# A change to a kernel

A Trainium2 kernel in raw Bass. Each change is traced through the code before it is run; then its result is given, and at the end why.

## The inputs

From the reference program:

~~~python
kernel_name = 'mk_pixart_seq_d4_seqx_r8_2be6e0'
~~~

The reference program's inputs, by name, type and shape:

~~~text
x: float32 [8, 56, 128]
ctx_1024: float32 [8, 1500, 128]
cond_1024: float32 [8, 128]
L0_xcond_Wq: float32 [128, 128]
L0_xcond_bq: float32 [128]
L0_xcond_Wkv: float32 [128, 256]
L0_xcond_bkv: float32 [256]
L0_xcond_Wp: float32 [128, 128]
L0_xcond_bp: float32 [128]
L0_xcond_Wss_q: float32 [128, 256]
L0_xcond_bss_q: float32 [256]
L0_xcond_Wss_kv: float32 [128, 256]
L0_xcond_bss_kv: float32 [256]
L1_xcond_ln_gamma: float32 [128]
L1_xcond_ln_beta: float32 [128]
L1_xcond_Wq: float32 [128, 128]
L1_xcond_Wk: float32 [128, 128]
L1_xcond_Wv: float32 [128, 128]
L1_xcond_router_W: float32 [384, 3]
L1_xcond_router_b: float32 [3]
L1_xcond_e_w1: float32 [3, 384, 256]
L1_xcond_e_b1: float32 [3, 256]
L1_xcond_e_w2: float32 [3, 256, 128]
L1_xcond_e_b2: float32 [3, 128]
L1_xcond_gate_w1: float32 [384, 128]
L1_xcond_gate_b1: float32 [128]
L1_xcond_gate_w2: float32 [128, 128]
L1_xcond_gate_b2: float32 [128]
L1_xcond_out_w: float32 [128, 128]
L1_xcond_out_b: float32 [128]
L2_xcond_W_mod: float32 [128, 768]
L2_xcond_b_mod: float32 [768]
L2_xcond_W_qkv: float32 [128, 384]
L2_xcond_b_qkv: float32 [384]
L2_xcond_W_proj: float32 [128, 128]
L2_xcond_b_proj: float32 [128]
L2_xcond_W_qc: float32 [128, 128]
L2_xcond_b_qc: float32 [128]
L2_xcond_W_kvc: float32 [128, 256]
L2_xcond_b_kvc: float32 [256]
L2_xcond_W_cproj: float32 [128, 128]
L2_xcond_b_cproj: float32 [128]
L2_xcond_W_mlp1: float32 [128, 512]
L2_xcond_b_mlp1: float32 [512]
L2_xcond_W_mlp2: float32 [512, 128]
L2_xcond_b_mlp2: float32 [128]
L3_xcond_adaln_w: float32 [128, 768]
L3_xcond_adaln_b: float32 [768]
L3_xcond_qkv_w: float32 [128, 384]
L3_xcond_qkv_b: float32 [384]
L3_xcond_sa_proj_w: float32 [128, 128]
L3_xcond_sa_proj_b: float32 [128]
L3_xcond_q_w: float32 [128, 128]
L3_xcond_q_b: float32 [128]
L3_xcond_kv_w: float32 [128, 256]
L3_xcond_kv_b: float32 [256]
L3_xcond_ca_proj_w: float32 [128, 128]
L3_xcond_ca_proj_b: float32 [128]
L3_xcond_fc1_w: float32 [128, 512]
L3_xcond_fc1_b: float32 [512]
L3_xcond_fc2_w: float32 [512, 128]
L3_xcond_fc2_b: float32 [128]
~~~

## The kernel

This version passes the check below. Parts that the changes do not touch are left out, as marked.

~~~python
from contextlib import ExitStack
import concourse.bass as bass
import numpy as np
from concourse import mybir
F32 = mybir.dt.float32
BF16 = mybir.dt.bfloat16
ALU = mybir.AluOpType
ACT = mybir.ActivationFunctionType
AX = mybir.AxisListType
B, LQ, D = 8, 56, 128
S = 1500
NH, HD = 16, 8
NT = B * LQ
NC = 12
CK = S // NC
KB = 500
NJ = S // KB
# ... lines 18 to 24 left out
SLOTS = [(0, 0), (0, 1), (0, 2), (1, 0), (1, 1), (2, 0)]
# ... lines 26 to 33 left out
E_N = 3
# ... lines 35 to 65 left out
MOD = {m[0]: n for n, m in enumerate(MODS)}
# ... lines 67 to 81 left out
ANCHORED = [*[("L1_router_W", e, "router_b", e) for e in range(E_N)], ("L1_gate_w1", 0, "L1_gate_b1", 0),
# ... lines 83 to 90 left out
REPLICA = 16 * len(SLOTS)
# ... lines 92 to 99 left out
class Ticks:
    def __init__(self, sem, names):
        assert len(set(names)) == len(names), [n for n in names if names.count(n) > 1]
        self.sem, self.names, self.at = sem, names, 0
    def done(self, ins, name):
        assert self.names[self.at] == name, (self.names[self.at], name)
        self.at += 1
        return ins.then_inc(self.sem, 1)
    def after(self, name):
        return self.names.index(name) + 1
class Periods:
    def __init__(self, sem, steps):
        self.sem, self.names, self.leads = sem, [n for n, _ in steps], [d for _, d in steps]
# ... lines 113 to 119 left out
    def done(self, ins, name):
        i = self.names.index(name)
        assert i >= self.at, name
        step = i + 1 - self.at
        assert self.has[self.leads[i]] and not any(self.has[d] for d in self.leads[self.at:i]), name
        self.at = i + 1
        if not any(self.has[d] for d in self.leads[i + 1:]):
            step += len(self.names) - i - 1
            self.at = len(self.names)
        return ins.then_inc(self.sem, step)
# ... lines 130 to 134 left out
    def after(self, name, n):
        return n * len(self.names) + self.place(name, 0)
def wait_steps(eng, n, *steps):
    last = {}
    for plan, name, d in steps:
        last[plan] = max(last.get(plan, -9999), plan.place(name, d))
# ... lines 141 to 149 left out
def later_periods(body, eng, after_first=None):
# ... lines 151 to 162 left out
def pixart_program(nc, ctx_nat, ctx_T, x_T, cond_T, weights, vectors, identity, out):
    ctx = ExitStack()
    with ctx:
# ... lines 166 to 169 left out
        def sem(name):
            return ctx.enter_context(nc.semaphore(name))
# ... lines 172 to 174 left out
        ident = sb("ident", [D, D])
        cond_sb = sb("cond_sb", [D, B])
# ... lines 177 to 179 left out
        mean_mat = sb("mean_mat", [D, D])
# ... lines 181 to 215 left out
        anchors = sb("anchors", [D, len(ANCHORED), B])
        score_ps = pb("score_ps", [D, 2, 2, 512])
        oacc_ps = pb("oacc_ps", [D, 512])
        ring_ps = pb("ring_ps", [D, RING, 512])
# ... lines 220 to 223 left out
        def vec(name, j=0, half=False):
            at = V_AT[name] + j
            return (vec_half if half else vec_sb)[:, at:at + 1]
# ... lines 227 to 236 left out
        def window(c):
            return D if c < NC - 1 else CK
# ... lines 239 to 242 left out
        def mod(name):
            return mod_sb[:, MOD[name], :].unsqueeze(2).broadcast_to([D, B, LQ])
# ... lines 245 to 248 left out
        minus_half_keys = sb("minus_half_keys", [CK, NC])
        eps_keys = sb("eps_keys", [CK, 2, NC])
        minus_one_keys = sb("minus_one_keys", [CK, NC])
        consts_ready = sem("constants_ready")
        settled = sem("settled")
        ev_t = T(6)
# ... lines 255 to 260 stand in the diff
            return slice(FIRST_ROW + slot, FIRST_ROW + slot + 15 * ROW_STEP + 1, ROW_STEP)
        def load_context(sp, to, n, loaded):
            sp.dma_start(to[0:NAT_SPLIT, :, :], ctx_nat[n, 0:NAT_SPLIT]).then_inc(loaded, 16)
            sp.dma_start(to[NAT_SPLIT:CK, :, :], ctx_nat[n, NAT_SPLIT:CK]).then_inc(loaded, 16)
        def stack_queries(sp, ready, stacked, parts=range(3)):
            for part in parts:
                ready(sp, part)
                for slot, (_, qpart) in enumerate(SLOTS):
                    if qpart == part:
                        sp.dma_start(qstack[slot_rows(slot), 0:PAIRS * B * QB]
                                     .rearrange("r (p k) -> r p k", p=PAIRS),
                                     qpart_sb[:, part, :, :, :].rearrange("r b e q -> r (b e q)"))\
                            .then_inc(stacked, 16)
        def stack_keys(sp, src, part, u, cols, stacked):
            for slot, (kpart, _) in enumerate(SLOTS):
                if kpart == part:
                    sp.dma_start(kstack[slot_rows(slot), u, :, cols], src[:, part, cols])\
                        .then_inc(stacked, 16)
        class Heads:
            def __init__(self, tag, wkey, wval, bkey, bval, hat, modulated=False):
                self.tag, self.wkey, self.wval, self.bkey, self.bval = tag, wkey, wval, bkey, bval
                self.hat, self.modulated = hat, modulated
# ... lines 283 to 326 left out
                for eng, order in self.orders.items():
                    for which in (False, True):
                        steps = [(n, lead(n)) for n in order if context(eng, n) == which]
                        kind = "context" if which else "attention"
                        self.plans[eng, which] = Periods(sem(f"{tag}_{eng}_{kind}_done"), steps) if steps else None
                self.loaded = [sem(f"{tag}_contextT_loaded{u}") for u in range(2)] if not hat else None
                self.nat_loaded = [sem(f"{tag}_context_loaded{u}") for u in range(2)] if hat else None
                self.stacked = [[sem(f"{tag}_keys_stacked{u}_columns{j}") for j in J] for u in range(2)]
# ... lines 335 to 356 left out
            def context_T(self, u):
                return ctxT_sb[:, :] if self.hat else nat_sb[:, u, :, :].rearrange("p c k -> p (c k)")[:, 0:S]
            def at(self, eng, name, d=0):
                return self.plans[eng, self.context(eng, name)], name, d
            def after(self, eng, name, n):
                plan = self.at(eng, name)[0]
                return plan.sem, plan.after(name, n)
            def done(self, eng, ins, name):
                self.at(eng, name)[0].done(ins, name)
# ... lines 366 to 393 left out
            def pe_step(self, pe):
                def emit(name, batch, prev, cur, nxt):
                    n, u, half = batch
                    free = self.ring_read(name) if name in self.bank else []
                    ps = ring_ps[:, self.bank[name], :] if name in self.bank else None
                    if name[0] == "T":
                        wait_steps(pe, n, self.at("pool", f"hat{name[1:]}"), *free)
# ... lines 401 to 404 left out
                    elif name[0] == "K":
                        j = int(name[1:])
                        if self.loaded and j == 0:
                            pe.wait_ge(self.loaded[u], 16 * (half + 1))
                        wait_steps(pe, n, *([self.at("act", f"T{j}")] if self.hat else []), *free)
# ... lines 410 to 423 left out
                    elif name[0] == "M":
                        j, p = (int(t) for t in name[1:].split("."))
                        if p == 0:
                            pe.wait_ge(self.stacked[u][j], REPLICA * (half + 1))
                        if name == self.mm[0]:
                            pe.wait_ge(self.qstacked, REPLICA)
# ... lines 430 to 433 left out
                    elif name[0] == "S":
# ... lines 435 to 438 left out
                        elif prev:
                            need.append(self.at("act", f"E{NC - 2 + c}", -1))
                        wait_steps(pe, n, *need)
                        for p in range(PAIRS):
                            at = (p % 4) * 2 * LQ
                            last = pe.matmul(score_ps[0:window(c), c % 2, p // 4, at:at + 2 * LQ],
                                             kstack[:, u, p, c * CK:c * CK + window(c)],
                                             queries(p, n), start=True, stop=True)
                    elif name[0] == "P":
# ... lines 448 to 451 left out
                        def attend(c, g, tile, at):
                            h0, nh = GROUPS[g]
                            return pe.matmul(oacc_ps[tile * GW:(tile + 1) * GW, at:at + nh * LQ],
                                             val_sb[0:CK, u, c, g * GW:(g + 1) * GW],
                                             prob_sb[0:CK, c % PROBS, h0 * LQ:(h0 + nh) * LQ],
                                             start=(c == 0 and g < 4), stop=(c >= NC - 2), skip_group_check=True)
                        for c in (2 * k, 2 * k + 1):
                            for g in range(4):
                                attend(c, g, g, 0)
                        for c in (2 * k, 2 * k + 1):
# ... lines 462 to 467 stand in the diff
                            pe.transpose(ps[0:LQ, 128 * i:128 * i + D], o_sb[:, i * LQ:(i + 1) * LQ], ident[:, :])
                        for i in (3, 4):
                            at = 384 + 64 * (i - 3)
# ... lines 471 to 476 stand in the diff
                    self.done("pe", last, name)
                return emit
            def act_step(self, act):
                def emit(name, batch, prev, cur, nxt):
                    n, u, half = batch
                    ps = ring_ps[:, self.bank[name], :] if name in self.bank else None
                    if name[0] == "T":
# ... lines 484 to 487 left out
                        if self.modulated:
                            ins = act.activation(dst, src, ACT.Identity,
                                                 bias=mod_sb[:, MOD["L0.shift_kv"], bass.ds(n, 1)],
# ... lines 491 to 493 left out
                    elif name[0] in "kK":
                        j = int(name[-1])
                        cols, src = slice(j * KB, (j + 1) * KB), ring_ps[:, self.bank[f"K{j}"], 0:KB]
                        if name[0] == "k":
                            act.wait_ge(*self.after("pe", f"K{j}", n))
                            if nxt:
                                act.wait_ge(self.stacked[1 - u][j], REPLICA * (half + 1 if u else half))
                                wait_steps(act, n, self.at("pool", f"k2.{j}", -1))
# ... lines 502 to 532 left out
            def dve_step(self, dve):
                def view(base, off, dims):
                    return bass.AP(tensor=base.tensor, offset=base.offset + off, ap=[list(base.ap[0])] + dims)
                def emit(name, batch, prev, cur, nxt):
                    n, u, half = batch
# ... lines 538 to 551 left out
                    elif name == "part1":
                        ins = dve.scalar_tensor_tensor(maxparts[:, :, 1], max1[:, :], -1.0, maxb[:, :],
# ... lines 554 to 567 left out
                    elif name == "norm0":
                        dve.wait_ge(*self.after("dve", "sum1", n))
                        ins = dve.tensor_tensor(view(on_sb[:, :], 0, [[8, 3], [24, 4], [1, 8]]),
                                                view(ps_ot, 0, [[136, 3], [GW, 4], [1, 8]]),
                                                view(osum_r[:, :], 0, [[1, 3], [3, 4], [0, 8]]), ALU.mult)
                    elif name == "norm1":
                        ins = dve.tensor_tensor(view(on_sb[:, :], 96, [[8, 2], [16, 2], [1, 8]]),
# ... lines 575 to 582 left out
            def pool_step(self, pool):
                def emit(name, batch, prev, cur, nxt):
                    n, u, half = batch
                    if name == "deps":
                        if nxt:
                            pool.wait_ge(*self.after("pool", f"hat{NJ - 1}", n - 1))
                        pool.wait_ge(stats_kept, STATS_AT[n] + 1 if self.modulated and isinstance(n, int) else B)
                        settle(pool)
                        ins = pool.tensor_tensor(norm_now[:, 2, :], ctx_mv[:, n, :, 1],
                                                 eps_keys[:, 0 if self.modulated else 1, :], ALU.add)
                    elif name == "dpow":
                        pool.wait_ge(*self.after("pool", "deps", n))
                        ins = pool.tensor_tensor(norm_now[:, 0, :], norm_now[:, 2, :], minus_half_keys[:, :], ALU.pow)
                    elif name == "norm":
                        settle(pool)
                        ins = pool.tensor_tensor(norm_now[:, 1, :], ctx_mv[:, n, :, 0], minus_one_keys[:, :], ALU.mult)
                    elif name[0:3] == "hat":
                        j = int(name[3:])
                        if j == 0:
                            pool.wait_ge(*self.after("pool", "norm", n))
                            pool.wait_ge(self.nat_loaded[u], NAT_DMAS * (half + 1))
                            if nxt:
                                pool.wait_ge(*self.after("pe", f"T{NJ - 1}", n - 1))
# ... lines 606 to 609 left out
                    else:
# ... lines 611 to 613 left out
                        if name[0] == "r":
                            pool.wait_ge(*self.after("act", f"K{j}", n))
                            ins = pool.tensor_tensor(rest, rest, part_sb[:, 0, cols], ALU.subtract)
# ... lines 617 to 620 left out
                        else:
                            pool.wait_ge(*self.after("pool", f"k1.{j}", n))
                            ins = pool.tensor_tensor(part_sb[:, 2, cols], rest, part_sb[:, 1, cols], ALU.subtract)
# ... lines 624 to 627 left out
            def first_context(self, eng, engine, third=None):
                only = None if third is None else lambda name: name[0] in ("T", "kK", "V")[third]
                self.first_part(eng, engine, only, third in (None, 0), third in (None, 2))
            def first_part(self, eng, engine, only, starts=False, ends=False):
                self.run(eng, engine, self.emitter(eng)(engine), None, None, None, (0, 0, 0), only, starts, ends)
            def clear_rows(self, pool, own_scores):
                pool.wait_ge(own_scores, B)
                pool.wait_ge(*self.after("pool", f"k2.{NJ - 1}", 0))
# ... lines 636 to 642 left out
            def load_T(self, sp, n, u):
                sp.dma_start(self.context_T(u), ctx_T[n]).then_inc(self.loaded[u], 16)
            def sync_batch(self, sp, before, this):
                n, u, half = this
                last = isinstance(n, int) and n == B - 1
                if before and not last:
                    if self.hat:
                        sp.wait_ge(*self.after("pool", f"hat{NJ - 1}", before[0]))
                        self.load_nat(sp, n + 1, 1 - u)
                    else:
                        sp.wait_ge(*self.after("pe", f"V{NJ - 1}", before[0]))
                        self.load_T(sp, n + 1, 1 - u)
                for j in range(NJ):
                    if not isinstance(n, int) or n >= 2:
                        sp.wait_ge(*self.after("pe", f"S{(j + 1) * CJ - 1}", n - 2))
                        settle(sp)
                    for part, (eng, name) in enumerate((("act", "k0"), ("pool", "k1"), ("pool", "k2"))):
                        sp.wait_ge(*self.after(eng, f"{name}.{j}", n))
                        stack_keys(sp, part_sb, part, u, slice(j * KB, (j + 1) * KB), self.stacked[u][j])
            def sync_load(self, sp):
                if self.hat:
# ... lines 664 to 675 left out
        class Own:
            def __init__(self, tag, wval, bval):
                self.wval, self.bval = wval, bval
                names = ("values_made", "values_in", "max_scores", "maxima", "max_parts", "shifts_turned", "shifts_in",
                         "scores", "probs", "attended", "sums", "normed", "turned", "finished", "rows_clear",
                         "shifts_placed", "queries_stacked", "keys_stacked")
# ... lines 682 to 692 stand in the diff
                pe.wait_ge(s["rows_clear"], 1)
                pe.wait_ge(s["queries_stacked"], REPLICA)
                pe.wait_ge(s["keys_stacked"], REPLICA)
                for k in range(B // 2):
                    pe.wait_ge(s["maxima"], k + 1)
                    for i in range(2):
                        n = 2 * k + i
                        for p in range(PAIRS):
# ... lines 701 to 706 stand in the diff
                    .then_inc(s["shifts_turned"], 1)
                def scores(n, r):
                    for p in range(PAIRS):
                        at = (p % 4) * 2 * LQ
                        last = pe.matmul(score_ps[:, r, p // 4, at:at + 2 * LQ], kstack[:, 1, p, n * LQ:n * LQ + D],
                                         queries(p, n), start=True, stop=True)
                    last.then_inc(s["scores"], 1)
                def pair(i, more):
                    pe.wait_ge(s["normed"], i + 1)
                    for r in range(2):
                        pe.wait_ge(s["probs"], 2 * i + r + 1)
                        for h in range(NH):
                            last = pe.matmul(oacc_ps[0:LQ, (r * NH + h) * OW:(r * NH + h + 1) * OW],
# ... lines 720 to 725 left out
                    pe.wait_ge(s["normed"], i + 2)
                    pe.wait_ge(s["finished"], i + 1)
                    for r in range(2):
                        last = pe.transpose(ring_ps[:, 1, r * LQ:(r + 1) * LQ], own_out[:, r, :], ident[0:LQ, 0:LQ])
# ... lines 730 to 735 stand in the diff
                for i in range(B // 2):
                    pair(i, i < B // 2 - 1)
            def scalar(self, act, meanwhile):
                s = self.s
                act.wait_ge(s["values_made"], 1)
                for i in range(2):
                    act.copy(own_val[:, 4 * i:4 * i + 4, :, 0:HD],
                             score_ps[0:LQ, 0, i, :].rearrange("p (b h k) -> p b h k", b=4, k=HD))\
# ... lines 744 to 750 left out
                with act.Fori(0, B // 2) as i:
                    for r in range(2):
                        act.wait_ge(s["scores"], 2 * i + r + 1)
                        act.wait_ge(s["attended"], 2 * i + r + 1)
                        act.activation(prob_sb[0:LQ, r, :].rearrange("p (h q) -> p h q", h=2),
                                       score_ps[0:LQ, r, :, 0:HALF], ACT.Exp).then_inc(s["probs"], 1)
# ... lines 757 to 800 left out
        class Evidence:
            def __init__(self):
                self.pe = Periods(sem("ev_pe_done"), [("PT0", 0), ("PT1", 0), ("S", 1), ("U", 0)])
# ... lines 804 to 806 left out
                self.loaded = [sem(f"ev_contextT_loaded{u}") for u in range(2)]
                self.nat_loaded = [sem(f"ev_context_loaded{u}") for u in range(2)]
                self.bank = {"PT0": 0, "PT1": 1, "U": 2}
            def context_T(self, u):
                return (part_flat if u else ctxT_sb[:, :])[:, 0:S]
            def probs(self, u):
                return (prob_flat if u else key_sb[:, :])[0:LQ, 0:S]
            def scores(self):
                return score_ps[0:LQ, :, :, :].rearrange("p a b c -> p (a b) c")[:, 0:NJ, 0:KB]
            def tensor(self, pe, before):
                P, A, V, G = self.pe, self.act, self.dve, self.pool
                before(pe)
                def body(cur, nxt):
# ... lines 820 to 825 stand in the diff
                            for c in range(6):
                                k0 = (6 * i + c) * CK
                                last = pe.transpose(ring_ps[0:CK, self.bank[f"PT{i}"], c * LQ:(c + 1) * LQ],
                                                    self.probs(u)[:, k0:k0 + CK], ident[0:LQ, 0:LQ])
                            P.done(last, f"PT{i}")
                    if nxt:
                        n, u, half = nxt
                        pe.wait_ge(self.loaded[u], 16 * (half + 1))
                        pe.wait_ge(G.sem, G.after("q", n))
                        for j in range(NJ):
                            last = pe.matmul(self.scores()[:, j, :], xslice[:, u, :],
                                             self.context_T(u)[:, j * KB:(j + 1) * KB], start=True, stop=True)
                        P.done(last, "S")
                    if cur:
                        n, u, half = cur
                        pe.wait_ge(A.sem, A.after("PT1", n))
                        pe.wait_ge(self.nat_loaded[u], NAT_DMAS * (half + 1))
                        for c in range(NC):
                            pe.matmul(ring_ps[:, self.bank["U"], 0:LQ], nat_sb[0:CK, u, c, :],
                                      hat_sb[:, c, 0:LQ], start=(c == 0), stop=(c == NC - 1))
                        P.done(pe.matmul(ring_ps[:, self.bank["U"], 64:64 + LQ], s_rec[:, 0:1].broadcast_to([LQ, D]),
                                         ident[0:LQ, 0:LQ], start=True, stop=True), "U")
                    P.end()
                periods(pe, body)
            def scalar(self, act):
                P, A, V = self.pe, self.act, self.dve
                def body(cur, nxt):
                    A.start(act, {0: cur, 1: nxt})
                    if cur:
                        n, u, half = cur
# ... lines 856 to 859 left out
                    if nxt:
                        n, u, half = nxt
                        act.wait_ge(V.sem, V.after("max", n))
# ... lines 863 to 866 left out
            def vector(self, dve):
                P, A, V = self.pe, self.act, self.dve
                def body(cur, nxt):
                    V.start(dve, {0: cur, 1: nxt})
                    if cur:
                        n, u, half = cur
                        dve.wait_ge(A.sem, A.after("E", n))
                        V.done(dve.reciprocal(s_rec[:, :], s_sum[:, u, :]), "rec")
                    if nxt:
                        n, u, half = nxt
                        dve.wait_ge(P.sem, P.after("S", n))
                        V.done(dve.tensor_reduce(s_max[:, u, :], self.scores(), AX.XY, ALU.max, negate=True), "max")
                    if cur:
                        n, u, half = cur
                        dve.wait_ge(P.sem, P.after("U", n))
                        V.done(dve.tensor_copy(sum_rep[:, :], ring_ps[:, self.bank["U"], 64:64 + LQ]), "rep")
                        dve.wait_ge(V.sem, V.after("rep", n))
                        V.done(dve.tensor_tensor(by_batch(o_t)[:, n, :], ring_ps[:, self.bank["U"], 0:LQ], sum_rep[:, :],
                                                 ALU.mult), "U")
                    V.end()
                periods(dve, body)
            def gpsimd(self, pool, before):
                P, G = self.pe, self.pool
                before(pool)
                def body(cur, nxt):
                    G.start(pool, {0: cur, 1: nxt})
                    if nxt:
                        n, u, half = nxt
                        if cur:
                            pool.wait_ge(P.sem, P.after("S", cur[0]))
                            settle(pool)
                        G.done(pool.tensor_copy(xslice[:, u, :], by_batch(q_t)[:, n, :]), "q")
                    G.end()
# ... lines 900 to 908 stand in the diff
                    n, u, half = cur
                    sp.wait_ge(P.sem, P.after("S", n))
                    sp.dma_start(self.context_T(u), ctx_T[n + 2]).then_inc(self.loaded[u], 16)
# ... lines 912 to 914 left out
        class Dense:
# ... lines 916 to 922 left out
            def ps(self, name):
                return self.banks[self.pe.names.index(name) % len(self.banks)]
            def bank_free(self, pe, name):
                i = self.pe.names.index(name) - len(self.banks)
                if i >= 0:
                    _, reader, step = self.products[i]
                    plan = self.act if reader == "act" else self.dve
                    pe.wait_ge(plan.sem, plan.after(step))
            def product(self, pe, name, pairs, out=None):
                self.bank_free(pe, name)
                for k, (lhsT, rhs) in enumerate(pairs):
                    last = pe.matmul(self.ps(name) if out is None else out, lhsT, rhs, start=(k == 0),
                                     stop=(k == len(pairs) - 1))
                self.pe.done(last, name)
            @staticmethod
            def ln_products(t):
                return [(f"{t}.mean", "dve", f"{t}.xc"), (f"{t}.var", "dve", f"{t}.vs"), (f"{t}.rep", "dve", f"{t}.xh")]
# ... lines 940 to 949 stand in the diff
                    last = pe.matmul(self.ps(f"{t}.var")[0:TOK, c:c + 1], T(6)[:, c * TOK:(c + 1) * TOK],
                                     mean_mat[:, 0:1], start=True, stop=True)
# ... lines 952 to 957 stand in the diff
                    last = pe.matmul(self.ps(f"{t}.rep")[:, c * TOK:(c + 1) * TOK],
                                     tok_rstd[:, c:c + 1].broadcast_to([TOK, D]), ident[0:TOK, 0:TOK],
                                     start=True, stop=True)
                self.pe.done(last, f"{t}.rep")
            def ln_pool(self, pool, t):
                pool.wait_ge(self.dve.sem, self.dve.after(f"{t}.vs"))
                self.pool.done(pool.tensor_tensor(tok_rstd[:, :], tok_var[:, :], minus_half[:, :], ALU.pow), f"{t}.rs")
            def step(self, dve, ins, name):
                self.dve.done(ins, name)
# ... lines 967 to 985 left out
            def to_blocks(self, act, parts=range(3)):
                for part in parts:
                    act.wait_ge(self.dve.sem, self.dve.after(f"q.{'012'[part]}"))
                    for e in range(2):
                        half = slice(64 * e, 64 * e + 64)
                        self.act.done(act.copy(qpart_sb[half, part, :, e, :], by_batch(qsplit_sb[half, part, :])),
# ... lines 992 to 998 left out
        L = Dense
        BLOCKS = [f"b{part}{e}" for part in range(3) for e in range(2)]
        d0 = Dense("d0", [("ln.mean", "dve", "ln.xc"), ("ln.var", "dve", "ln.vs"), ("mods0", "dve", "mods0"),
                          ("ln.rep", "dve", "ln.xh"), ("q", "dve", "q"), ("mods1", "dve", "mods1")],
                   ["tanh", *BLOCKS],
                   ["ln.xc", "ln.sq", "silu", "ln.vs", "half", "fold", "mods0", "scales0", "ln.xh", "m.scaled", "m.shifted",
                    "q", *[f"q.{s}" for s in "0r12"], "mods1", "scales1"],
# ... lines 1006 to 1013 stand in the diff
        def own_products(t):
            return [*L.ln_products(t), (f"{t}.q", "dve", f"{t}.q"), (f"{t}.k", "dve", f"{t}.k")]
        def own_values(t):
            return [*L.ln_values(t), f"{t}.scaled", f"{t}.shifted", f"{t}.q", *[f"q.{s}" for s in "0r12"], f"{t}.k", *[f"k.{s}" for s in "0r12"]]
        d2 = Dense("d2", [("ev", "dve", "ev"), *[(f"l{e}", "dve", f"l{e}") for e in range(E_N)],
# ... lines 1019 to 1021 left out
                          ("out", "dve", "outg"), *own_products("own")],
                   ["gt", *[f"p{e}" for e in range(E_N)], "gt2", *[f"t{e}{r}" for e, r in H], *BLOCKS],
                   ["ev", *[f"l{e}" for e in range(E_N)], "m01", "m", *[f"d{e}" for e in range(E_N)],
                    "gu", "gh", "s01", "s", "r", *[f"p{e}" for e in range(E_N)], "g",
                    *[f"u{e}{r}" for e, r in H], *[f"h{e}{r}" for e, r in H],
                    "o0", "r0", "o1", "r1", "a1", "o2", "r2", "a2", "outg", "x", *own_values("own")])
        att_own = {"L2": Own("own2", w("L2_W_qkv", 0, 256, 128), vec("L2_b_qkv", 2)),
                   "L3": Own("own3", w("L3_qkv_w", 0, 256, 128), vec("L3_qkv_b", 2))}
        att_ctx = {"L2": Heads("att2", w("L2_W_kvc", 0, 0, 128), w("L2_W_kvc", 0, 128, 128), vec("L2_b_kvc", 0),
                               vec("L2_b_kvc", 1), hat=True),
                   "L3": Heads("att3", w("L3_kv_w", 0, 0, 128), w("L3_kv_w", 0, 128, 128), vec("L3_kv_b", 0),
                               vec("L3_kv_b", 1), hat=False)}
        NAMES = {"L2": dict(qkv="L2_W_qkv", qkv_b="L2_b_qkv", proj="L2_W_proj", proj_b="L2_b_proj", q="L2_W_qc",
                            q_b="L2_b_qc", cproj="L2_W_cproj", cproj_b="L2_b_cproj", w1="L2_W_mlp1", b1="L2_b_mlp1",
                            w2="L2_W_mlp2", b2="L2_b_mlp2"),
                 "L3": dict(qkv="L3_qkv_w", qkv_b="L3_qkv_b", proj="L3_sa_proj_w", proj_b="L3_sa_proj_b", q="L3_q_w",
                            q_b="L3_q_b", cproj="L3_ca_proj_w", cproj_b="L3_ca_proj_b", w1="L3_fc1_w", b1="L3_fc1_b",
                            w2="L3_fc2_w", b2="L3_fc2_b")}
        d_mid = {l: Dense(f"dm{l}", [("proj", "dve", "y"), *L.ln_products("ln"), ("q", "dve", "q")], BLOCKS,
                          ["y", "y.gated", "y.x", *L.ln_values("ln"), "q", *[f"q.{s}" for s in "0r12"]]) for l in ("L2", "L3")}
        J4 = range(4)
        def end_part(l, follow):
            return Dense(f"de{l}", [("proj", "dve", "x"), *L.ln_products("ln"), *[(f"u{j}", "dve", f"u{j}") for j in J4],
                                    ("y", "dve", "y"), *(own_products("own") if follow else [])],
                         [*[f"sq{j}" for j in J4], *[f"t{j}" for j in J4], *(BLOCKS if follow else [])],
                         ["x", *L.ln_values("ln"), "m.scaled", "m.shifted",
                          *[f"{s}{j}" for s in ("u", "in", "h") for j in J4],
# ... lines 1049 to 1055 stand in the diff
        def own_dve(d, dve, l):
            d.ln_dve(dve, "own", 1e-6)
            d.modulate(dve, f"{l}.scale_a", f"{l}.shift_a", "own")
            dve.wait_ge(d.pe.sem, d.pe.after("own.q"))
            d.step(dve, dve.tensor_scalar(q_t, d.ps("own.q"), vec(NAMES[l]["qkv_b"], 0), HD ** -0.5, ALU.add, ALU.mult),
                   "own.q")
            d.split(dve, q_t, [qsplit_sb[:, i, :] for i in range(3)], "q")
            dve.wait_ge(d.pe.sem, d.pe.after("own.k"))
            d.step(dve, dve.tensor_scalar(k_t, d.ps("own.k"), vec(NAMES[l]["qkv_b"], 1), None, ALU.add), "own.k")
            d.split(dve, k_t, [kpart_sb[:, i, :] for i in range(3)], "k")
        def anchored(k, c):
            name, block, _, _ = ANCHORED[k]
            if name == "L1_router_W":
                return w(name, c, block, 1).broadcast_to([D, D])
            if name == "L1_gate_w1":
                return w(name, c)
            return w(name, 3 * block[0] + c, block[1] * D, D)
        def anchor(k):
            return anchors[:, k, :].unsqueeze(2).broadcast_to([D, B, LQ])
# ... lines 1075 to 1080 left out
        def ready(d, name):
            return lambda eng, part="": eng.wait_ge(d.dve.sem, d.dve.after(f"{name}{part}"))
        def queries_ready(d):
            return lambda eng, part: eng.wait_ge(d.act.sem, d.act.after(f"b{part}1"))
        a0, a2, a3 = att0, att_ctx["L2"], att_ctx["L3"]
        own2, own3 = att_own["L2"], att_own["L3"]
# ... lines 1087 to 1093 left out
        stats_done = sem("statistics_done")
        stats_kept = sem("statistics_kept")
        STATS_AT = {n: n for n in range(B)}
        def stats_buffer(n):
# ... lines 1098 to 1103 stand in the diff
        loaded_wm = sem("modulation_weights_loaded")
        loaded_w1 = sem("other_weights_loaded")
        loaded_w3 = sem("last_weights_loaded")
        loaded_x = sem("tokens_loaded")
# ... lines 1108 to 1110 left out
        def _(sp):
            sp.dma_start(x_t, x_T).then_inc(loaded_x, 16)
            a0.load_nat(sp, 0, 0)
            sp.wait_ge(loaded_early, 32)
            a0.load_nat(sp, 1, 1)
# ... lines 1116 to 1119 left out
            a0.sync_batch(sp, None, (0, 0, 0))
            sp.wait_ge(stats_done, STATS_AT[2] + 1)
            load_context(sp, stats_buffer(7), 7, stats_loaded[7])
            sp.wait_ge(keys_cleared, 3)
            a0.sync_later(sp)
# ... lines 1125 to 1131 stand in the diff
            own2.sync(sp, queries_ready(d2), ready(d2, "k."), ready(d2, "own.xc"))
            sp.dma_start(w_sb[:, w1:w1 + L3_COLS], weights[:, W_L3:W_L3 + L3_COLS]).then_inc(loaded_w3, 16)
            own2.sync_shifts(sp)
            a2.sync_batch(sp, None, (0, 0, 0))
            stack_queries(sp, queries_ready(d_mid["L2"]), a2.qstacked)
            a2.sync_later(sp)
            sp.wait_ge(*a2.after("pe", f"S{NC - 1}", B - 1))
            a3.sync_load(sp)
            own3.sync(sp, queries_ready(d_end["L2"]), ready(d_end["L2"], "k."), lambda eng: None)
            own3.sync_shifts(sp)
            a3.sync_batch(sp, None, (0, 0, 0))
            stack_queries(sp, queries_ready(d_mid["L3"]), a3.qstacked)
            a3.sync_later(sp)
# ... lines 1145 to 1149 left out
        def _(pool):
            pool.memset(mean_mat[:, :], 1.0 / D).then_inc(consts_ready, 1)
# ... lines 1152 to 1162 left out
            pool.sem_inc(a0.rows_clear, 1)
# ... lines 1164 to 1168 left out
            own2.gpsimd(pool, lambda eng: eng.wait_ge(*last_output(evi)),
# ... lines 1170 to 1175 left out
            own3.gpsimd(pool, lambda eng: eng.wait_ge(*a2.after("pe", f"S{NC - 1}", B - 1)),
                        lambda eng: eng.wait_ge(*a2.after("pool", f"k2.{NJ - 1}", B - 1)))
            for t in ("ln", "own"):
                d_end["L2"].ln_pool(pool, t)
            a3.first_context("pool", pool)
            a3.clear_rows(pool, own3.s["scores"])
            d_mid["L3"].ln_pool(pool, "ln")
            a3.later("pool", pool)
            d_end["L3"].ln_pool(pool, "ln")
        @block.tensor
        def _(pe):
            pe.wait_ge(consts_ready, CONSTS)
            d = d0
            def modulations(which, step):
                for i, (_, name, _, j) in enumerate(MODS[which]):
                    last = pe.matmul(d0.ps(step)[:, i * B:(i + 1) * B], w(name, 0, j * D, D), cond_silu[:, :],
                                     start=True, stop=True)
                d0.pe.done(last, step)
            def first_modulations():
                pe.wait_ge(loaded_w0, 16)
                pe.wait_ge(d0.dve.sem, d0.dve.after("silu"))
# ... lines 1197 to 1203 stand in the diff
            a0.first_context("pe", pe, 1)
            pe.wait_ge(loaded_wm, 16)
            d.bank_free(pe, "mods1")
            modulations(MODS_LATER, "mods1")
# ... lines 1208 to 1270 stand in the diff
        def _(act):
            d = d0
            w0, w1 = W_AT["L2_W_mod"][0], W_AT["L1_Wq"][0]
            act.dma_start(cond_sb[:, :], cond_T).then_inc(loaded_cond, 16)
            act.dma_start(vec_sb[:, :], vectors).then_inc(loaded_early, 16)
            act.dma_start(ident[:, :], identity).then_inc(loaded_early, 16)
            act.dma_start(w_sb[:, 0:w0], weights[:, 0:w0]).then_inc(loaded_w0, 16)
            act.wait_ge(loaded_cond, 16)
            d.act.done(act.activation(cond_t[:, :], cond_sb[:, :], ACT.Tanh, scale=0.5), "tanh")
            act.dma_start(w_sb[:, w0:w1], weights[:, w0:w1]).then_inc(loaded_wm, 16)
            act.wait_ge(consts_ready, CONSTS)
            def fill(to, source, scale):
                return act.activation(to, source.broadcast_to([to.shape[0], to.shape[1]]), ACT.Copy, scale=scale)
            fill(qstack[:, :].bitcast(F32), mean_mat[:, 0:1], 0.0).then_inc(queries_cleared, 1)
            fill(qpart_sb[:, :, :, :, :].rearrange("p a b e q -> p (a b e q)").bitcast(F32), mean_mat[:, 0:1], 0.0)\
# ... lines 1286 to 1290 left out
            a0.first_context("act", act, 0)
# ... lines 1292 to 1297 left out
            fill(key_stack(1), mean_mat[:, 0:1], 0.0).then_inc(keys_cleared, 1)
# ... lines 1299 to 1331 left out
        def _(dve):
# ... lines 1333 to 1338 left out
            def statistics(n):
                k = STATS_AT[n]
                if n < 2:
                    dve.wait_ge(a0.nat_loaded[n], NAT_DMAS)
# ... lines 1343 to 1367 left out
            def after_variances():
                dve.wait_ge(loaded_early, 32)
                d.step(dve, dve.tensor_scalar(vec_half[:, :], vec_sb[:, :], 0.5, None, ALU.mult), "half")
                d.step(dve, dve.tensor_tensor(fold_sb[:, :], ident[:, 0:64], ident[:, 64:D], ALU.add), "fold")
# ... lines 1372 to 1374 left out
            d.ln_dve(dve, "ln", 1e-5, after_sums, after_variances)
            d.modulate(dve, "L0.scale_q", "L0.shift_q", "m")
            dve.wait_ge(d.pe.sem, d.pe.after("q"))
            d.step(dve, dve.tensor_scalar(q_t, d.ps("q"), vec("L0_bq"), HD ** -0.5, ALU.add, ALU.mult), "q")
# ... lines 1379 to 1383 left out
            a0.later("dve", dve, lambda: [statistics(n) for n in (5, 6, 7)])
            d = d1
            dve.wait_ge(d.pe.sem, d.pe.after("proj"))
            d.step(dve, dve.scalar_tensor_tensor(x_t, d.ps("proj"), vec("L0_bp"), x_t, ALU.add, ALU.add), "x")
            d.ln_dve(dve, "ln", 1e-5)
            d.step(dve, dve.tensor_scalar(xh_t, xh_t, vec("L1_ln_gamma"), vec("L1_ln_beta"), ALU.mult, ALU.add), "nx")
            dve.wait_ge(d.pe.sem, d.pe.after("q"))
# ... lines 1391 to 1399 stand in the diff
            d = d2
            dve.wait_ge(d.pe.sem, d.pe.after("ev"))
            d.step(dve, dve.tensor_copy(ev_t, d.ps("ev")), "ev")
            for e in range(E_N):
# ... lines 1404 to 1439 left out
            for l in ("L2", "L3"):
                d, nm = d_mid[l], NAMES[l]
                dve.wait_ge(d.pe.sem, d.pe.after("proj"))
                d.step(dve, dve.tensor_scalar(T(8), d.ps("proj"), vec(nm["proj_b"]), None, ALU.add), "y")
# ... lines 1444 to 1450 left out
                dve.wait_ge(d.pe.sem, d.pe.after("proj"))
                d.step(dve, dve.scalar_tensor_tensor(x_t, d.ps("proj"), vec(nm["cproj_b"]), x_t, ALU.add, ALU.add), "x")
# ... lines 1453 to 1501 left out
~~~

## The check

Each version is built for the chip and then run in the instruction-level simulator with its race detector on. The run must end, and the outputs must be finite and agree with the reference within bounds. A version can fail by a data race, a semaphore race, a deadlock, NaN or inf, wrong values, a read of memory that it has not written, or a refusal by the build. The simulator fills memory that was never written with NaN and refuses most reads of bytes that still belong to an earlier tile. The race detector takes semaphore waits and drains, with what follows from them, as order. Queue order serves between TensorE's matmuls and transposes, except in the row-tile case below; on another engine it does not order a compute instruction's write after an earlier compute instruction's read, whatever the distance. It also counts as data races, when nothing orders them, two engines on one PSUM bank and 32-partition quadrant, reads included; two matmuls from different row tiles of one tiling mode into one bank and quadrant; and two Pool instructions in which different Q7 cores both read or both write the same 16 partitions, the cores being counted from each operand's start partition. A wait on an engine's compute instruction covers its earlier compute instructions. Most reads of SBUF or PSUM bytes last written under another tensor's name are refused, padding included.

## Change 1, to the kernel above

~~~diff
--- before.py
+++ after.py
@@ -255,6 +255,12 @@
         logit = (q_t, k_t, o_t)
         hidden = [T(9), T(10), T(11), T(13), scratch(0), scratch(1)]
         curve = [T(8), T(14), scratch(2), scratch(3), scratch(4), scratch(5)]
+        busy_lhs = mean_mat[:, :].bitcast(BF16)[:, 0:D]
+        busy_rhs = ident[:, :].bitcast(BF16).unsqueeze(1).broadcast_to([D, 2, 2 * D])
+        def keep_busy(pe, count, out=None):
+            out = oacc_ps[:, :] if out is None else out
+            for _ in range(count):
+                pe.matmul(out.rearrange("p (a k) -> p a k", a=2), busy_lhs, busy_rhs, start=True, stop=True)
         def settle(eng):
             eng.sem_inc(settled, 1)
         def slot_rows(slot):
@@ -462,6 +468,8 @@
                             for g in (4, 5):
                                 last = attend(c, g, 2 * (c % 2) + g - 4, 3 * LQ)
                     elif name == "OT":
+                        if not cur:
+                            keep_busy(pe, 2, score_ps[:, 0, 0, :])
                         wait_steps(pe, n, self.at("dve", "O"), *free)
                         settle(pe)
                         for i in range(3):
@@ -471,6 +479,8 @@
                             last = pe.matmul(ps[0:LQ, at:at + 64], o_sb[:, i * LQ:(i + 1) * LQ], fold_sb[:, :],
                                              start=True, stop=True)
                     elif name == "OTT":
+                        if not cur:
+                            keep_busy(pe, 4)
                         wait_steps(pe, n, self.at("dve", "norm1"), *free)
                         settle(pe)
                         last = pe.transpose(ps[:, 0:LQ], on_sb[:, :], ident[0:LQ, 0:LQ])
@@ -682,11 +692,11 @@
                 self.s = {n: sem(f"{tag}_{n}") for n in names}
             def tensor(self, pe, x_ready, meanwhile, meanwhile_read):
                 s = self.s
-                x_ready(pe)
                 for b in range(B):
                     last = pe.matmul(score_ps[0:LQ, 0, b // 4, (b % 4) * D:(b % 4 + 1) * D], by_batch(xh_t)[:, b, :],
                                      self.wval, start=True, stop=True)
                 last.then_inc(s["values_made"], 1)
+                x_ready(pe)
                 meanwhile(0)
                 meanwhile(1)
                 pe.wait_ge(s["values_in"], 2)
@@ -701,6 +711,7 @@
                             last = pe.matmul(score_ps[:, k % 2, i, p * LQ:(p + 1) * LQ], queries(p, n, D),
                                              kstack[:, 1, p, n * LQ:(n + 1) * LQ], start=True, stop=True)
                     last.then_inc(s["max_scores"], 1)
+                keep_busy(pe, 8)
                 pe.wait_ge(s["max_parts"], 1)
                 meanwhile_read(1)
                 pe.transpose(ring_ps[:, 0, 0:D], own_maxparts[:, :, :, :].rearrange("r t p b -> r (t p b)"), ident[:, :])\
@@ -730,6 +741,7 @@
                     last.then_inc(s["turned"], 1)
                 pe.wait_ge(s["shifts_in"], 1)
                 meanwhile(2)
+                keep_busy(pe, 3)
                 pe.wait_ge(s["shifts_placed"], 16)
                 for r in range(2):
                     scores(r, r)
@@ -820,6 +832,7 @@
                     P.start(pe, {0: cur, 1: nxt})
                     if cur:
                         n, u, half = cur
+                        keep_busy(pe, 6)
                         pe.wait_ge(V.sem, V.after("rec", n))
                         settle(pe)
                         for i in range(2):
@@ -900,9 +913,15 @@
                 periods(pool, body)
             def sync(self, sp):
                 P = self.pe
+                sp.wait_ge(*a0.after("pool", f"hat{NJ - 1}", B - 1))
                 for u in range(2):
-                    sp.dma_start(self.context_T(u), ctx_T[u]).then_inc(self.loaded[u], 16)
                     load_context(sp, nat_sb[:, u, :, :], u, self.nat_loaded[u])
+                sp.wait_ge(*a0.after("pe", f"V{NJ - 1}", B - 1))
+                sp.dma_start(self.context_T(0), ctx_T[0]).then_inc(self.loaded[0], 16)
+                for j in range(NJ):
+                    sp.wait_ge(a0.stacked[1][j], REPLICA * (B // 2))
+                sp.wait_ge(*a0.after("pool", f"k2.{NJ - 1}", B - 1))
+                sp.dma_start(self.context_T(1), ctx_T[1]).then_inc(self.loaded[1], 16)
                 def body(cur, nxt):
                     if not cur or isinstance(cur[0], int) and cur[0] >= B - 2:
                         return
@@ -940,10 +959,15 @@
             @staticmethod
             def ln_values(t):
                 return [f"{t}.xc", f"{t}.sq", f"{t}.vs", f"{t}.xh"]
-            def ln_pe(self, pe, t, x_ready, after_var=None):
+            def ln_pe(self, pe, t, x_ready, after_mean=None, after_var=None, waits=0):
+                keep_busy(pe, waits)
                 if x_ready:
                     pe.wait_ge(self.dve.sem, self.dve.after(x_ready))
                 self.product(pe, f"{t}.mean", [(mean_mat[:, :], x_t)])
+                if after_mean:
+                    after_mean()
+                else:
+                    keep_busy(pe, 5)
                 pe.wait_ge(self.dve.sem, self.dve.after(f"{t}.sq"))
                 self.bank_free(pe, f"{t}.var")
                 for c in range(4):
@@ -952,6 +976,8 @@
                 self.pe.done(last, f"{t}.var")
                 if after_var:
                     after_var()
+                else:
+                    keep_busy(pe, 5)
                 pe.wait_ge(self.pool.sem, self.pool.after(f"{t}.rs"))
                 self.bank_free(pe, f"{t}.rep")
                 for c in range(4):
@@ -1006,8 +1032,7 @@
                    [score_ps[:, a, b, 0:NT] for a in range(2) for b in range(2)])
         att0 = Heads("att0", w("L0_Wkv", 0, 0, 128), w("L0_Wkv", 0, 128, 128), vec("L0_bkv", 0), vec("L0_bkv", 1),
                      hat=True, modulated=True)
-        d1 = Dense("d1", [("proj", "dve", "x"), *L.ln_products("ln"), ("q", "dve", "q"), ("qk", "dve", "qk"),
-                         ("anchors", "dve", "anchors")],
+        d1 = Dense("d1", [("proj", "dve", "x"), *L.ln_products("ln"), ("q", "dve", "q"), ("qk", "dve", "qk")],
                    [], ["x", *L.ln_values("ln"), "nx", "q", "qk", "anchors"])
         evi = Evidence()
         H = [(e, r) for e in range(E_N) for r in range(2)]
@@ -1049,7 +1074,8 @@
                           "y", "y.gated", "y.x", *(own_values("own") if follow else [])])
         d_end = {"L2": end_part("L2", True), "L3": end_part("L3", False)}
         def own_pe(d, pe, l, x_ready):
-            d.ln_pe(pe, "own", x_ready)
+            d.ln_pe(pe, "own", x_ready, waits=6)
+            keep_busy(pe, 8)
             pe.wait_ge(d.dve.sem, d.dve.after("own.shifted"))
             d.product(pe, "own.q", [(w(NAMES[l]["qkv"], 0, 0, 128), xh_t)])
             d.product(pe, "own.k", [(w(NAMES[l]["qkv"], 0, 128, 128), xh_t)])
@@ -1098,6 +1124,7 @@
             at = W_AT["L1_Wq"][0] + (n - 2) % 5 * NC * D
             spare = tok[0:CK, 7:11, :].rearrange("p a k -> p (a k)")[:, 0:NC * D] if n == 6 else                 w_sb[0:CK, at:at + NC * D]
             return spare.rearrange("p (c k) -> p c k", k=D)
+        anchors_made = sem("anchor_products_made")
         loaded_cond = sem("condition_loaded")
         loaded_early = sem("constants_loaded")
         loaded_w0 = sem("first_weights_loaded")
@@ -1125,7 +1152,6 @@
             w1 = W_AT["L1_Wq"][0]
             sp.wait_ge(stats_kept, B)
             sp.dma_start(w_sb[:, w1:W_L3], weights[:, w1:W_L3]).then_inc(loaded_w1, 16)
-            sp.wait_ge(*a0.after("pe", f"S{NC - 1}", B - 1))
             evi.sync(sp)
             sp.wait_ge(*last_output(evi))
             a2.sync_load(sp)
@@ -1197,7 +1223,8 @@
                 modulations(MODS_L0, "mods0")
                 pe.wait_ge(loaded_early, 32)
             pe.wait_ge(loaded_x, 16)
-            d.ln_pe(pe, "ln", None, first_modulations)
+            d.ln_pe(pe, "ln", None, lambda: None, first_modulations)
+            keep_busy(pe, 8)
             pe.wait_ge(d.dve.sem, d.dve.after("m.shifted"))
             d.product(pe, "q", [(w("L0_Wq"), xh_t)])
             a0.first_context("pe", pe, 0)
@@ -1208,63 +1235,78 @@
             a0.first_context("pe", pe, 2)
             a0.later("pe", pe)
             d = d1
+            def anchor_products(ks):
+                for k in ks:
+                    last = pe.matmul(score_ps[:, 1, 1, k * B:(k + 1) * B], anchored(k, 2), cond_sb[:, :], start=True,
+                                     stop=True)
+                last.then_inc(anchors_made, 1)
+            half = len(ANCHORED) // 2
+            keep_busy(pe, 1)
             pe.wait_ge(*last_output(att0))
             pe.wait_ge(loaded_w1, 16)
             d.product(pe, "proj", [(w("L0_Wp"), o_t)])
-            d.ln_pe(pe, "ln", "x")
+            d.ln_pe(pe, "ln", "x", lambda: anchor_products(range(half)),
+                    lambda: anchor_products(range(half, len(ANCHORED))), waits=3)
+            keep_busy(pe, 4)
             pe.wait_ge(d.dve.sem, d.dve.after("nx"))
             d.product(pe, "q", [(w("L1_Wq"), xh_t)])
+            keep_busy(pe, 2)
             pe.wait_ge(d.dve.sem, d.dve.after("q"))
             d.product(pe, "qk", [(w("L1_WkT"), k_t)])
-            pe.wait_ge(d.dve.sem, d.dve.after("ln.xh"))
-            for k in range(len(ANCHORED)):
-                last = pe.matmul(d.ps("anchors")[:, k * B:(k + 1) * B], anchored(k, 2), cond_sb[:, :], start=True,
-                                 stop=True)
-            d.pe.done(last, "anchors")
+            keep_busy(pe, 4)
             evi.tensor(pe, lambda eng: eng.wait_ge(d1.dve.sem, d1.dve.after("qk")))
             d = d2
+            keep_busy(pe, 2)
             pe.wait_ge(*last_output(evi))
             d.product(pe, "ev", [(w("L1_Wv"), o_t)])
+            keep_busy(pe, 2)
             pe.wait_ge(d.dve.sem, d.dve.after("ev"))
             combined = (xh_t, ev_t)
             for e in range(E_N):
                 d.product(pe, f"l{e}", [(anchored(e, c), combined[c]) for c in range(2)])
             d.product(pe, "g1", [(anchored(E_N, c), combined[c]) for c in range(2)])
+            keep_busy(pe, 16)
             pe.wait_ge(d.dve.sem, d.dve.after("gh"))
             d.product(pe, "g2", [(w("L1_gate_w2"), T(8))])
             for e, r in H:
                 d.product(pe, f"u{e}{r}", [(anchored(E_N + 1 + 2 * e + r, c), combined[c]) for c in range(2)])
             for e in range(E_N):
+                keep_busy(pe, 0 if e else 12)
                 pe.wait_ge(d.dve.sem, d.dve.after(f"h{e}1"))
                 d.product(pe, f"o{e}", [(w("L1_e_w2", 2 * e + r), hidden[2 * e + r]) for r in range(2)])
+            keep_busy(pe, 10)
             pe.wait_ge(d.dve.sem, d.dve.after("a2"))
             d.product(pe, "out", [(w("L1_out_w"), T(14))])
             own_pe(d, pe, "L2", "x")
-            pe.wait_ge(d.dve.sem, d.dve.after("own.k"))
             own2.tensor(pe, ready(d2, "own.k"), lambda i: a2.first_context("pe", pe, i),
                         lambda i: pe.wait_ge(*a2.after("act", ("T2", "K2", "V2")[i], 0)))
             for l in ("L2", "L3"):
                 d, nm = d_mid[l], NAMES[l]
+                keep_busy(pe, 2)
                 pe.wait_ge(*last_output(att_own[l]))
                 d.product(pe, "proj", [(w(nm["proj"]), o_t)])
-                d.ln_pe(pe, "ln", "y.x")
+                d.ln_pe(pe, "ln", "y.x", waits=8)
+                keep_busy(pe, 2)
                 pe.wait_ge(d.dve.sem, d.dve.after("ln.xh"))
                 d.product(pe, "q", [(w(nm["q"]), xh_t)])
+                keep_busy(pe, 2)
                 pe.wait_ge(d.dve.sem, d.dve.after("q"))
                 att_ctx[l].later("pe", pe)
                 d = d_end[l]
+                keep_busy(pe, 1)
                 pe.wait_ge(*last_output(att_ctx[l]))
                 d.product(pe, "proj", [(w(nm["cproj"]), o_t)])
-                d.ln_pe(pe, "ln", "x")
+                d.ln_pe(pe, "ln", "x", waits=3)
+                keep_busy(pe, 8)
                 pe.wait_ge(d.dve.sem, d.dve.after("m.shifted"))
                 for j in J4:
                     d.product(pe, f"u{j}", [(w(nm["w1"], 0, j * D, D), xh_t)])
+                keep_busy(pe, 20)
                 pe.wait_ge(d.dve.sem, d.dve.after("h3"))
                 d.product(pe, "y", [(w(nm["w2"], j), T(8 + j)) for j in J4])
                 if l == "L2":
                     pe.wait_ge(loaded_w3, 16)
                     own_pe(d, pe, "L3", "y.x")
-                    pe.wait_ge(d.dve.sem, d.dve.after("own.k"))
                     own3.tensor(pe, ready(d, "own.k"), lambda i: a3.first_context("pe", pe, i),
                                 lambda i: i and pe.wait_ge(*a3.after("act", ("", "K2", "V2")[i], 0)))
         @block.scalar
@@ -1391,9 +1433,9 @@
             d.step(dve, dve.tensor_copy(k_t, d.ps("q")), "q")
             dve.wait_ge(d.pe.sem, d.pe.after("qk"))
             d.step(dve, dve.tensor_scalar(q_t, d.ps("qk"), D ** -0.5, None, ALU.mult), "qk")
-            dve.wait_ge(d.pe.sem, d.pe.after("anchors"))
+            dve.wait_ge(anchors_made, 2)
             for k, (_, _, bias, j) in enumerate(ANCHORED):
-                last = dve.tensor_scalar(anchors[:, k, :], d.ps("anchors")[:, k * B:(k + 1) * B], vec(bias, j), None,
+                last = dve.tensor_scalar(anchors[:, k, :], score_ps[:, 1, 1, k * B:(k + 1) * B], vec(bias, j), None,
                                          ALU.add)
             d.step(dve, last, "anchors")
             evi.vector(dve)
~~~

### Trace

1. Hunks in order.
 - `keep_busy`: `count` bf16 matmuls from `mean_mat` and `ident` into one whole bank, `oacc_ps` by default.
 - OT and OTT: when `not cur`, 2 into `score_ps[:, 0, 0, :]` and 4 into `oacc_ps`.
 - `Own.tensor`: `x_ready` moves behind the value matmuls; `keep_busy` 8 and 3 added.
 - Evidence `tensor`: 6 per period. Evidence `sync`: new waits, loads reordered, and the S11 wait removed in the sync block.
 - `ln_pe`: `after_mean`, `waits` and fillers.
 - d1: the "anchors" product leaves the PE list; its matmuls go to `score_ps[:, 1, 1]` with semaphore `anchors_made`.
 - `own_pe` and the PE body: fillers; two `own.k` waits removed. DVE waits `anchors_made` 2.

2. Operand legality. `mean_mat` [128,128] fp32 viewed as bf16 is [128,256], cut to 128 columns. `ident` becomes [128,256], then [128,2,256] by a step-0 dim. The output `[D, 512]` rearranges to [128,2,256] fp32, which is 2 KiB, one bank. Moving size is 512, the limit in the Trainium skill's TensorE page. The halves of 1/128 and 1.0 are finite bf16 values. The bitcast keeps the tensor's name. Legal.

3. Are `ident` and `mean_mat` written before the first filler? PE opens with `pe.wait_ge(consts_ready, CONSTS)`. In d0's `ln_pe`, `waits=0`, `after_mean` is a lambda and `after_var` is `first_modulations`, so no filler runs inside. `first_modulations` ends with `pe.wait_ge(loaded_early, 32)`, and both early DMAs (vectors, identity) make 32. The first `keep_busy(pe, 8)` follows. Closed.

4. Does a filler hit `oacc_ps` while DVE still reads it? In context attention DVE copies it at "O"; OT has `wait_steps(pe, n, self.at("dve", "O"), ...)`, and OTT's filler comes after OT's wait in PE order. The body of "O" is not printed, but norm0 and norm1 read `ps_ot` and `osum_r`, not oacc. The `keep_busy(pe, 1)` before `last_output(att_ctx[l])` and before `last_output(att0)` also follow OT.

5. For Own, `keep_busy(pe, 2)` precedes `last_output(att_own[l])`. Is the last pair's oacc read finished? `pair(3)` contains `pe.wait_ge(s["normed"], i + 2)`, that is 5, at function-body level; a first pair asks for 1, so the count carries an offset of one and 5 means four pairs normed. Then comes `finished`. What is outstanding afterwards is the read of ring bank 1. Fillers 8 and 3 precede every own pair, with the preceding layer's O already consumed. Closed.

6. Do fillers damage accumulation? They set has_written over the bank. The next attend has `start=(c == 0 and g < 4)` on all four tiles before any g=4,5 matmul, clearing each quadrant. Fillers come only after a batch's attends or outside them, because OTT's filler needs `not cur`. The filler uses the full 128-row tile, so no two row tiles of one mode meet.

7. OT's filler goes into score bank (0,0) before its own wait. Could ACT still be reading scores there? The preceding P steps read `prob_sb` written by E10 and E11, so they must wait on them (the wait lines 448-451 are left out). A wait on E11 covers E10. With `not cur` no S follows in that attention. No finding from the printed lines.

8. The move of `x_ready`. Value matmuls read `xh_t` and write score banks (0,0) and (0,1). `own_pe` waits `own.shifted`, the last writer of xh before q and k. Could DVE still be reading `own.q` or `own.k` in one of those banks? The default banks (lines 916-922) are left out. d0 alone passes score banks explicitly among the printed constructors, while d2 and d_end pass none, which points to another default. `x_ready` still precedes `meanwhile(0)`, which writes ring banks. ACT may now copy values during own.k; `own_val`'s memory is not printed, so no overlap is shown.

9. Anchors. Does `score_ps[:, 1, 1]` collide? On entry ACT's a0 reads are past. Evidence scores flatten (a b) and take `0:NJ` = 3, banks (0,0), (0,1), (1,0); (1,1) stays out. Anchor indices reach E_N+1+2·2+1 = 9, so ten entries and 80 columns. The two halves are 0..4 and 5..9, each with one increment, and DVE waits 2. Weights: `loaded_w1` is waited on before proj. `cond_sb` was read by tanh, then silu, which PE waited for. The first later write of (1,1) is own2's max scores, behind many DVE waits after "anchors". The d1 PE list and calls agree: proj, mean, var, rep, q, qk. The DVE list keeps "anchors". Closed.

10. Evidence sync, early loads.
 - nat_sb: reader is pool's hat. Wait hat2 of batch 7 covers earlier hats. Statistics of batches 0 and 1 read nat too, but SP has waited `stats_kept` B. Both halves are free.
 - ctxT_sb: written by ACT T, read by PE K and V. The wait on V2 of batch 7 covers K and, through them, T.
 - `part_flat`, u=1: `part_sb` is read by stacking DMAs and pool r/k2. Batch 7 is u=1, its fourth use; six slots × 16 = 96, times 4 = 384 = `REPLICA * (B // 2)`, the full total, so no partial count can pass. Batch 6's DMAs (u=0): ACT's k0 of batch 7 waits `stacked[0]` at 96·(3+1), and SP waited for that k0 before issuing batch 7's stacks. Pool k2 of batch 7 is waited on directly.

11. Does the removed S11 wait protect more? Evidence probabilities reuse `key_sb` and `prob_flat`, but ACT writes them only after the first S product and max, and PE reaches that after `last_output(att0)`. Deadlock: SP has issued every a0 stack and load in `sync_later` first, so hat, V and k2 of batch 7 need nothing later from SP. Closed.

12. Evidence fillers each period touch oacc only, with no reader alive. The remaining fillers in d2 and d_mid fall between own or context attention in which oacc has been consumed. Their `keep_busy` before a wait reads constants only.

13. No fault follows from printed lines. The riskiest new access is the DMA into `part_flat` while a0 still attends, closed by the `REPLICA * (B // 2)` waits and k2. Residual doubt lies in unseen defaults: Dense banks and `own_val`'s place. The expectation is a pass.

Verdict before the run: it passes the check (chance of passing: 84 in 100).

### Result

The version passed the check. It also gave the right result on a Trainium2 chip.

## Why change 1 passed

A near version failed with a data race:

~~~text
PsumBankConflict: PSUM bank conflict (core 0): PE WRITE(ring_ps) and the earlier DVE READ(ring_ps) both use PSUM bank 6, partitions 0-31, and nothing orders them: the earlier instruction is DVE instruction #590 and engine PE is only synchronized with DVE instructions through #589.
[cut]
~~~

From that version to this one:

~~~diff
--- before.py
+++ after.py
@@ -693,9 +693,9 @@
             def tensor(self, pe, x_ready, meanwhile, meanwhile_read):
                 s = self.s
-                x_ready(pe)
                 for b in range(B):
                     last = pe.matmul(score_ps[0:LQ, 0, b // 4, (b % 4) * D:(b % 4 + 1) * D], by_batch(xh_t)[:, b, :],
                                      self.wval, start=True, stop=True)
                 last.then_inc(s["values_made"], 1)
+                x_ready(pe)
                 meanwhile(0)
                 meanwhile(1)
@@ -1279,5 +1279,5 @@
             d.product(pe, "out", [(w("L1_out_w"), T(14))])
             own_pe(d, pe, "L2", "x")
-            own2.tensor(pe, lambda eng: None, lambda i: a2.first_context("pe", pe, i),
+            own2.tensor(pe, ready(d2, "own.k"), lambda i: a2.first_context("pe", pe, i),
                         lambda i: pe.wait_ge(*a2.after("act", ("T2", "K2", "V2")[i], 0)))
             for l in ("L2", "L3"):
@@ -1308,5 +1308,5 @@
                     pe.wait_ge(loaded_w3, 16)
                     own_pe(d, pe, "L3", "y.x")
-                    own3.tensor(pe, lambda eng: None, lambda i: a3.first_context("pe", pe, i),
+                    own3.tensor(pe, ready(d, "own.k"), lambda i: a3.first_context("pe", pe, i),
                                 lambda i: i and pe.wait_ge(*a3.after("act", ("", "K2", "V2")[i], 0)))
         @block.scalar
~~~

The easiest place to break was the handover from the Dense products to `own2.tensor` and `own3.tensor`. The change drops `pe.wait_ge(d.dve.sem, d.dve.after("own.k"))` before both calls and moves `x_ready(pe)` behind the value matmuls, so PE issues these while DVE may still be reading the `own.q` and `own.k` products. What keeps this right is `x_ready(pe)`, which is `ready(d2, "own.k")` or `ready(d, "own.k")`, placed after the value matmuls and before `meanwhile(0)`, the first of the calls that run `first_context` and write `ring_ps`.

The near version passes `lambda eng: None` there. Its message reports a PE write and an earlier DVE read, both on `ring_ps`, in PSUM bank 6, partitions 0-31, with PE synchronized only through DVE #589 while the read is #590. The read is likely the `own.q` step on `d.ps("own.q")`: PE's last printed wait on DVE is for `own.shifted`, and the next DVE instruction in `own_dve` is `own.q`. The write is likely a ring product of `first_context`; the message names neither, nor which of the two layers. The wait on `own.k` covers both reads, because a wait on an engine's compute instruction covers its earlier compute instructions.

The value matmuls may go first because they write only `score_ps` banks (0,0) and (0,1) and read `xh_t`, ordered by the `own.shifted` wait. The rule, from the message, the check and the PSUM page: two engines on one bank and quadrant need an order, here a semaphore wait.

The trace in hindsight. The forecast was right. Step 8 decided it: "`x_ready` still precedes `meanwhile(0)`, which writes ring banks". Step 13 names another access, the DMA into `part_flat`, as riskiest, while the near fault lay at step 8. Recounted: 6 slots × 16 = 96, × 4 = 384; ten anchors, 80 columns; `normed` 5. Step 8 inferred the default banks from left-out lines; the near message, with a DVE read of `ring_ps`, fits that. Step 7 rested on left-out lines 448-451, and step 8 left `own_val`'s place open. The pass settles these for the checker, and the chip gave the right result.

To carry over. When a wait is moved later so that some matmuls can run early, list the PSUM banks that every matmul ahead of it writes, and check that it still stands before the first write to the bank its producer reads.
